# A change to a kernel

A Trainium2 kernel in raw Bass. Each change is traced through the code before it is run; then its result is given, and at the end why.

## The inputs

From the reference program:

~~~python
kernel_name = 'mk_xattn_ffn_d1_seqx_r8_1d4a5e'
~~~

The reference program's inputs, by name, type and shape:

~~~text
x: float32 [4, 256, 128]
ctx_768: float32 [4, 512, 96]
L0_xattn_Wq: float32 [128, 1024]
L0_xattn_Wk: float32 [96, 1024]
L0_xattn_Wv: float32 [96, 1024]
L0_xattn_Wo: float32 [1024, 128]
L0_xattn_bo: float32 [128]
L0_ffn_router_w: float32 [8, 128]
L0_ffn_router_b: float32 [8]
L0_ffn_w1: float32 [8, 128, 512]
L0_ffn_b1: float32 [8, 512]
L0_ffn_w2: float32 [8, 512, 128]
L0_ffn_b2: float32 [8, 128]
L0_ffn_gamma: float32 [128]
L0_ffn_beta: float32 [128]
~~~

## The kernel

This version passes the check below.

~~~python
from contextlib import ExitStack
import concourse.bass as bass
from concourse import mybir
ALU = mybir.AluOpType
ACT = mybir.ActivationFunctionType
F32 = mybir.dt.float32
F32R = mybir.dt.float32r
AX_X = mybir.AxisListType.X
EPS = 1e-5
def xattn_ffn_kernel(nc, x, ctxT, Wq, Wk, Wv, Wo, bo, w1, b1T, w2, b2, gamma, beta, out):
    P = 128
    N, D = x.shape
    C, NKB = ctxT.shape
    INNER = Wq.shape[1]
    DH = 64
    H = INNER // DH
    F = w1.shape[1]
    B = 4
    NQ, NK = N // B, NKB // B
    PAIRS = H // 2
    UNITS = B * PAIRS
    QT, KT, TT = NQ // P, NK // P, NQ // P
    NT = N // P
    FC = F // P
    LN_GROUPS = ((0, 2), (2, 6), (6, 8))
    HALF = INNER // 2
    SCALE = DH ** -0.5
    assert D == P and NK == 512 and QT == 2 and KT == 4 and FC == 4 and PAIRS == 8 and C <= P
    with ExitStack() as ctx:
        def sb(name, shape, dt=F32):
            return ctx.enter_context(nc.sbuf_tensor(name, shape, dt))
        def bank(name):
            return ctx.enter_context(nc.psum_tensor(name, [P, 512], F32))
        def sem(name):
            return ctx.enter_context(nc.semaphore(name))
        x_sb = sb("x_sb", [P, NT, D])
        wq_sb = sb("wq_sb", [D, INNER])
        wk_sb = sb("wk_sb", [C, INNER])
        ctx_sb = sb("ctx_sb", [C, NKB])
        wv_sb = sb("wv_sb", [C, INNER])
        wo_sb = sb("wo_sb", [P, PAIRS, D])
        w1_sb = sb("w1_sb", [D, F])
        w2_sb = sb("w2_sb", [P, FC, D])
        b1_sb = sb("b1_sb", [P, FC])
        rows = sb("rows", [P, 4, D])
        bo_b, b2_b, gamma_b, beta_b = (rows[:, k, :] for k in range(4))
        ctx_hi, ctx_lo = sb("ctx_hi", [C, NKB], F32R), sb("ctx_lo", [C, NKB], F32R)
        wv_hi, wv_lo = sb("wv_hi", [C, INNER], F32R), sb("wv_lo", [C, INNER], F32R)
        wq_hi, wq_lo = sb("wq_hi", [D, INNER], F32R), sb("wq_lo", [D, INNER], F32R)
        wk_hi, wk_lo = sb("wk_hi", [C, INNER], F32R), sb("wk_lo", [C, INNER], F32R)
        xnT_hi, xnT_lo = sb("xnT_hi", [D, N], F32R), sb("xnT_lo", [D, N], F32R)
        q_hh = sb("q_hh", [P, 2, 2, NQ], F32R)
        k_hl = sb("k_hl", [P, 2, 2, NK], F32R)
        q_lo = sb("q_lo", [P, 2, NQ], F32R)
        cv_hi = [sb(f"cv_hi{h}", [C, NK], F32R) for h in range(2)]
        cv_lo = [sb(f"cv_lo{h}", [C, NK], F32R) for h in range(2)]
        ident = sb("ident", [P, P])
        xn = sb("xn", [P, NT, D])
        values = sb("values", [P, KT, INNER])
        probs = sb("probs", [P, 4, NK])
        probsT = sb("probsT", [P, 2, 2, KT, NQ])
        negmax = sb("negmax", [P, 2, 4])
        den = sb("den", [P, 2, 4])
        rden = sb("rden", [P, 2, 4])
        attnT = sb("attnT", [P, 2, NQ])
        neghalf, eps = sb("neghalf", [P, NT]), sb("eps", [P, NT])
        st1, mv1 = sb("st1", [P, NT, 6]), sb("mv1", [P, NT, 2])
        ve1, rs1 = sb("ve1", [P, NT]), sb("rs1", [P, NT])
        st2, mv2 = sb("st2", [P, TT, 6]), sb("mv2", [P, TT, 2])
        ve2, rs2 = sb("ve2", [P, TT]), sb("rs2", [P, TT])
        st3, mv3 = sb("st3", [P, TT, 6]), sb("mv3", [P, TT, 2])
        ve3, rs3 = sb("ve3", [P, TT]), sb("rs3", [P, TT])
        carrier2, carrier3 = sb("carrier2", [P, 1]), sb("carrier3", [P, 1])
        credits = sb("credits", [P, 4])
        xbo = sb("xbo", [P, NT, D])
        x2 = sb("x2", [P, TT, D])
        x2b = sb("x2b", [P, TT, D])
        t_sb = sb("t_sb", [P, TT, D])
        tb2 = sb("tb2", [P, TT, D])
        tT = sb("tT", [D, NQ])
        hid = sb("hid", [P, FC, NQ])
        y_sb = sb("y_sb", [P, TT, D])
        yg = sb("yg", [P, TT, D])
        out_sb = sb("out_sb", [P, NT, D])
        score_bank = [bank(f"score_bank{i}") for i in range(2)]
        ptr_bank = bank("ptr_bank")
        pv_bank = bank("pv_bank")
        q_bank, k_bank = bank("q_bank"), bank("k_bank")
        v_bank = bank("v_bank")
        tail_bank = (*score_bank, q_bank, k_bank)
        wo_bank = bank("wo_bank")
        ld_x0, ld_x1, ld_wq, ld_wk, ld_wv = sem("ld_x0"), sem("ld_x1"), sem("ld_wq"), sem("ld_wk"), sem("ld_wv")
        ld_ctx0, ld_ctx1 = sem("ld_ctx0"), sem("ld_ctx1")
        ld_wo, ld_ffn, ld_rows = sem("ld_wo"), sem("ld_ffn"), sem("ld_rows")
        ld_cv = [sem("ld_cv0"), sem("ld_cv1")]
        consts_made = sem("consts_made")
        ctx_hi_made, ctx_lo_made = sem("ctx_hi_made"), sem("ctx_lo_made")
        ctx_rest = sem("ctx_rest")
        wk_hi_made, wk_lo_made = sem("wk_hi_made"), sem("wk_lo_made")
        wq_hi_made, wq_lo_made = sem("wq_hi_made"), sem("wq_lo_made")
        wv_hi_made, wv_lo_made = sem("wv_hi_made"), sem("wv_lo_made")
        w_rest = sem("w_rest")
        ln1_stats, ln1_aggr, ln1_eps, ln1_rstd = sem("ln1_stats"), sem("ln1_aggr"), sem("ln1_eps"), sem("ln1_rstd")
        xn_made, xT_done, xT_hi_made, xT_lo_made = sem("xn_made"), sem("xT_done"), sem("xT_hi_made"), sem("xT_lo_made")
        xbo_made = sem("xbo_made")
        q_done, q_hi_made, q_lo_made = sem("q_done"), sem("q_hi_made"), sem("q_lo_made")
        q_doubled = [sem("q_doubled0"), sem("q_doubled1")]
        k_done, k_hi_made, k_lo_made = sem("k_done"), sem("k_hi_made"), sem("k_lo_made")
        v_done, v_kept = sem("v_done"), sem("v_kept")
        scored, maxed, exped = sem("scored"), sem("maxed"), sem("exped")
        rden_made, normed, transposed = sem("rden_made"), sem("normed"), sem("transposed")
        ptr_kept = sem("ptr_kept")
        pv_done, attn_kept, wo_done = sem("pv_done"), sem("attn_kept"), sem("wo_done")
        ln2_stats, ln2_aggr, ln2_eps, ln2_rstd = (sem(s) for s in ("ln2_stats", "ln2_aggr", "ln2_eps", "ln2_rstd"))
        t_made, tb2_made = sem("t_made"), sem("tb2_made")
        ffn_done = sem("ffn_done")
        ffn_kept = sem("ffn_kept")
        y_made, ln3_stats, ln3_aggr, ln3_eps, ln3_rstd = (sem(s) for s in ("y_made", "ln3_stats", "ln3_aggr", "ln3_eps", "ln3_rstd"))
        wo_kept = sem("wo_kept")
        x2b_made, yg_made = sem("x2b_made"), sem("yg_made")
        out_made, stored = sem("out_made"), sem("stored")
        tail_hid = sem("tail_hid")
        tail_relu = [sem("tail_relu_act"), sem("tail_relu_dve")]
        def cols(b, n):
            return slice(b * n, b * n + n) if isinstance(b, int) else bass.ds(b * n, n)
        def after(b):
            return nc.s_assert_within(b + 1, 1, B - 1,
                                      skip_runtime_bounds_check_because="used only where b < B - 1")
        def before(b):
            return (b * (B - 1)) // B
        def when(eng, holds, cond, emit):
            if holds:
                emit()
            else:
                with eng.If(cond()):
                    emit()
        block = ctx.enter_context(nc.Block())
        @block.sync
        def _(sp):
            xt = x.rearrange("(t p) d -> p t d", p=P)
            sp.dma_start(x_sb[:, 0:TT, :], xt[:, 0:TT, :]).then_inc(ld_x0, 16)
            sp.dma_start(wk_sb[:, :], Wk).then_inc(ld_wk, 16)
            sp.dma_start(wv_sb[:, :], Wv).then_inc(ld_wv, 16)
            sp.dma_start(x_sb[:, TT:NT, :], xt[:, TT:NT, :]).then_inc(ld_x1, 16)
            def double_queries(u, par):
                sp.wait_ge(q_hi_made, u + 1)
                for h in range(2):
                    src, dst = slice(h * DH, h * DH + DH), slice(DH - h * DH, P - h * DH)
                    sp.dma_start(q_hh[dst, par, h, :].bitcast(F32), q_hh[src, par, h, :].bitcast(F32)).then_inc(q_doubled[par], 16)
            def move_context(half, bb):
                for dst, src in ((cv_hi[half], ctx_hi), (cv_lo[half], ctx_lo)):
                    sp.dma_start(dst[:, :].bitcast(F32), src[:, cols(bb, NK)].bitcast(F32)).then_inc(ld_cv[half], 16)
            double_queries(0, 0)
            double_queries(1, 1)
            for k, row in enumerate((bo, b2, gamma, beta)):
                sp.dma_start(rows[:, k, :], row.partition_broadcast(P)).then_inc(ld_rows, 16)
            sp.wait_ge(ctx_hi_made, 1)
            sp.wait_ge(ctx_lo_made, 1)
            move_context(1, 0)
            sp.dma_start(w1_sb[:, :], w1).then_inc(ld_ffn, 16)
            sp.dma_start(w2_sb[:, :, :], w2.rearrange("(c p) d -> p c d", p=P)).then_inc(ld_ffn, 16)
            sp.dma_start(b1_sb[:, :], b1T).then_inc(ld_ffn, 16)
            def store(fb):
                sp.dma_start(out[cols(fb, NQ), :].rearrange("(t p) d -> p t d", p=P),
                             out_sb[:, cols(fb, TT), :]).then_inc(stored, 16)
            with sp.Fori(0, B) as b:
                for p in range(PAIRS):
                    when(sp, p < PAIRS - 2, lambda: b < B - 1,
                         lambda: double_queries(b * PAIRS + p + 2, p % 2))
                    if p == 2:
                        with sp.If(b < B - 1):
                            sp.wait_ge(ctx_rest, b * 2 + 2)
                            sp.wait_ge(v_done, b * 8 + 4)
                            move_context(0, after(b))
                    if p == 4:
                        with sp.If(b < B - 1):
                            sp.wait_ge(v_done, b * 8 + 8)
                            move_context(1, after(b))
                    if p == 1:
                        with sp.If(b > 1):
                            sp.wait_ge(out_made, before(b) * TT + 1)
                            store(before(before(b)))
            sp.wait_ge(out_made, (B - 1) * TT + 1)
            store(B - 2)
            for t in range((B - 1) * TT, NT):
                sp.wait_ge(out_made, t + 2)
                sp.dma_start(out[t * P:t * P + P, :], out_sb[:, t, :]).then_inc(stored, 16)
            sp.wait_ge(stored, 16 * (B - 1 + TT))
        @block.gpsimd
        def _(pool):
            nc.gpsimd.memset(ident[:, :], 0.0).then_inc(consts_made, 1)
            nc.gpsimd.memset(neghalf[:, :], -0.5).then_inc(consts_made, 1)
            nc.gpsimd.memset(eps[:, :], EPS).then_inc(consts_made, 1)
            pool.wait_ge(consts_made, 3)
            nc.gpsimd.affine_select(out=ident[:, :], in_=ident[:, :], compare_op=ALU.not_equal, fill=1.0,
                                    base=0, pattern=[[-1, P]], channel_multiplier=1).then_inc(consts_made, 1)
            def rstd1(g):
                tiles = slice(*LN_GROUPS[g])
                pool.wait_ge(ln1_aggr, tiles.stop)
                nc.gpsimd.tensor_tensor(ve1[:, tiles], mv1[:, tiles, 1], eps[:, tiles], ALU.add).then_inc(ln1_eps, 1)
                pool.wait_ge(ln1_eps, g + 1)
                nc.gpsimd.tensor_tensor(rs1[:, tiles], ve1[:, tiles], neghalf[:, tiles], ALU.pow).then_inc(ln1_rstd, 1)
            def split(hi, lo, full, s_made, base):
                nc.gpsimd.tensor_copy(hi, full).then_inc(s_made, 1)
                pool.wait_ge(s_made, base + 1)
                nc.gpsimd.tensor_tensor(lo, full, hi.bitcast(F32), ALU.subtract).then_inc(s_made, 1)
            rstd1(0)
            upper = slice(HALF, INNER)
            pool.wait_ge(ld_wv, 16)
            split(wv_hi[:, upper], wv_lo[:, upper], wv_sb[:, upper], w_rest, 0)
            rstd1(1)
            rstd1(2)
            pool.wait_ge(ld_wk, 16)
            split(wk_hi[:, upper], wk_lo[:, upper], wk_sb[:, upper], w_rest, 2)
            pool.wait_ge(ld_wq, 16)
            split(wq_hi[:, upper], wq_lo[:, upper], wq_sb[:, upper], w_rest, 4)
            pool.wait_ge(ld_ctx1, 16)
            for b in range(1, B):
                c = cols(b, NK)
                split(ctx_hi[:, c], ctx_lo[:, c], ctx_sb[:, c], ctx_rest, 2 * b - 2)
            pool.wait_ge(ld_rows, 4 * 16)
            pool.wait_ge(ld_x0, 16)
            pool.wait_ge(ld_x1, 16)
            nc.gpsimd.tensor_tensor(xbo[:, :, :], x_sb[:, :, :],
                                    bo_b.unsqueeze(1).to_broadcast([P, NT, D]), ALU.add).then_inc(xbo_made, 1)
            def per_tile(row):
                return row.unsqueeze(1).to_broadcast([P, TT, D])
            with pool.Fori(0, B) as b:
                pool.wait_ge(ln2_aggr, b * TT + TT)
                nc.gpsimd.tensor_tensor(ve2[:, :], mv2[:, :, 1], eps[:, 0:TT], ALU.add).then_inc(ln2_eps, 1)
                pool.wait_ge(ln2_eps, b + 1)
                nc.gpsimd.tensor_tensor(rs2[:, :], ve2[:, :], neghalf[:, 0:TT], ALU.pow).then_inc(ln2_rstd, 1)
                nc.gpsimd.tensor_tensor(x2b[:, :, :], x2[:, :, :], per_tile(beta_b), ALU.add).then_inc(x2b_made, 1)
                pool.wait_ge(t_made, b * TT + TT)
                nc.gpsimd.tensor_tensor(tb2[:, :, :], t_sb[:, :, :], per_tile(b2_b), ALU.add).then_inc(tb2_made, 1)
                pool.wait_ge(ln3_aggr, b * TT + TT)
                nc.gpsimd.tensor_tensor(ve3[:, :], mv3[:, :, 1], eps[:, 0:TT], ALU.add).then_inc(ln3_eps, 1)
                pool.wait_ge(ln3_eps, b + 1)
                nc.gpsimd.tensor_tensor(rs3[:, :], ve3[:, :], neghalf[:, 0:TT], ALU.pow).then_inc(ln3_rstd, 1)
        @block.scalar
        def _(act):
            act.dma_start(ctx_sb[:, 0:NK], ctxT[:, 0:NK]).then_inc(ld_ctx0, 16)
            act.dma_start(wq_sb[:, :], Wq).then_inc(ld_wq, 16)
            act.dma_start(ctx_sb[:, NK:NKB], ctxT[:, NK:NKB]).then_inc(ld_ctx1, 16)
            act.dma_start(wo_sb[:, :, :], Wo.rearrange("(q p) d -> p q d", p=P)).then_inc(ld_wo, 16)
            def keep_xT_hi(g, src):
                lo, hi = LN_GROUPS[g]
                act.wait_ge(xT_done, g + 1)
                nc.scalar.activation(xnT_hi[:, lo * P:hi * P], src[:, 0:(hi - lo) * P], ACT.Copy).then_inc(xT_hi_made, 1)
            def keep_q_hi(u, par, src=q_bank):
                act.wait_ge(q_done, u + 1)
                for h in range(2):
                    r = slice(h * DH, h * DH + DH)
                    ins = nc.scalar.activation(q_hh[r, par, h, :], src[r, 0:NQ], ACT.Copy, scale=SCALE)
                ins.then_inc(q_hi_made, 1)
            def keep_k_hi(u, par, src=k_bank):
                act.wait_ge(k_done, u + 1)
                for h in range(2):
                    r = slice(h * DH, h * DH + DH)
                    ins = nc.scalar.activation(k_hl[r, par, h, :], src[r, :], ACT.Copy)
                ins.then_inc(k_hi_made, 1)
            def keep_values(n, half, kt, src=v_bank):
                act.wait_ge(v_done, n + 1)
                nc.scalar.activation(values[:, kt, half * HALF:half * HALF + HALF], src[:, :],
                                     ACT.Copy).then_inc(v_kept, 1)
            def exp_tile(n, par, i):
                act.wait_ge(maxed, n + 1)
                nc.scalar.activation(probs[:, i, :], score_bank[i % 2][:, :], ACT.Exp, bias=negmax[:, par, i:i + 1],
                                     accum_out=den[:, par, i:i + 1]).then_inc(exped, 1)
            def keep_transposed(n, par, i):
                h, qt = i // QT, i % QT
                act.wait_ge(transposed, n + 1)
                nc.scalar.activation(probsT[:, par, h, :, qt * P:qt * P + P],
                                     ptr_bank[:, :].rearrange("k (t q) -> k t q", t=KT),
                                     ACT.Copy).then_inc(ptr_kept, 1)
            def keep_tT(fb):
                act.wait_ge(ffn_done, fb * 4 + 1)
                nc.scalar.activation(tT[:, :], v_bank[:, 0:NQ], ACT.Copy).then_inc(ffn_kept, 1)
            def keep_hidden(fb, k):
                act.wait_ge(ffn_done, fb * 4 + 2 + k)
                for j in range(2):
                    c = 2 * k + j
                    ins = nc.scalar.activation(hid[:, c, :], v_bank[:, j * NQ:j * NQ + NQ], ACT.Relu,
                                               bias=b1_sb[:, c:c + 1])
                ins.then_inc(ffn_kept, 1)
            def high_half(hi, full, s_loaded, s_made):
                act.wait_ge(s_loaded, 16)
                nc.scalar.activation(hi, full, ACT.Copy).then_inc(s_made, 1)
            high_half(ctx_hi[:, 0:NK], ctx_sb[:, 0:NK], ld_ctx0, ctx_hi_made)
            high_half(wk_hi[:, 0:HALF], wk_sb[:, 0:HALF], ld_wk, wk_hi_made)
            high_half(wq_hi[:, 0:HALF], wq_sb[:, 0:HALF], ld_wq, wq_hi_made)
            high_half(wv_hi[:, 0:HALF], wv_sb[:, 0:HALF], ld_wv, wv_hi_made)
            keep_k_hi(0, 0, k_bank)
            keep_xT_hi(0, ptr_bank)
            keep_q_hi(0, 0)
            keep_k_hi(1, 1, score_bank[1])
            keep_q_hi(1, 1, wo_bank)
            exp_tile(0, 0, 0)
            keep_values(0, 0, 0)
            keep_values(1, 0, 1, pv_bank)
            exp_tile(1, 0, 1)
            keep_xT_hi(1, pv_bank)
            exp_tile(2, 0, 2)
            keep_values(2, 0, 2, ptr_bank)
            exp_tile(3, 0, 3)
            keep_xT_hi(2, wo_bank)
            keep_values(3, 0, 3)
            act.wait_ge(ld_ffn, 3 * 16)
            with act.Fori(0, B) as b:
                for p in range(PAIRS):
                    par, nxt = p % 2, (p + 1) % 2
                    n = b * (4 * PAIRS) + 4 * p
                    for i in range(4):
                        keep_transposed(n + i, par, i)
                        when(act, p < PAIRS - 1, lambda: b < B - 1, lambda: exp_tile(n + 4 + i, nxt, i))
                        if i == 0:
                            when(act, p < PAIRS - 2, lambda: b < B - 1,
                                 lambda: keep_q_hi(b * PAIRS + p + 2, par))
                        if i == 1:
                            when(act, p < PAIRS - 2, lambda: b < B - 1,
                                 lambda: keep_k_hi(b * PAIRS + p + 2, par))
                            if p == 3:
                                when(act, False, lambda: b > 0, lambda: keep_tT(before(b)))
                            if p in (4, 5):
                                when(act, False, lambda: b > 0, lambda: keep_hidden(before(b), p - 4))
                    when(act, p < 4, lambda: b < B - 1,
                         lambda: keep_values(b * 8 + 4 + p, 1 if p < 4 else 0, p % 4))
            keep_tT(B - 1)
            for c in range(0, FC, 2):
                act.wait_ge(tail_hid, c + 1)
                nc.scalar.activation(hid[:, c, :], tail_bank[c][:, 0:NQ], ACT.Relu,
                                     bias=b1_sb[:, c:c + 1]).then_inc(tail_relu[0], 1)
        @block.vector
        def _(dve):
            def stats(st, mv, src, tiles, s_stats, s_aggr, base, carrier=None):
                for k, t in enumerate(tiles):
                    nc.vector.bn_stats(st[:, t, :], src[:, t, :]).then_inc(s_stats, 1)
                for k, t in enumerate(tiles):
                    if isinstance(base, int):
                        dve.wait_ge(s_stats, base + k + 1)
                    elif k == 0:
                        dve.wait_ge(s_stats, base + len(tiles))
                        nc.vector.memset(carrier[:, :], 0.0)
                    nc.vector.bn_aggr(mv[:, t, :], st[:, t, :]).then_inc(s_aggr, 1)
            def apply_norm(dst, src, mv, rs, t, s_made):
                nc.vector.tensor_scalar(dst[:, t, :], src[:, t, :], mv[:, t, 0:1], rs[:, t:t + 1],
                                        ALU.subtract, ALU.mult).then_inc(s_made, 1)
            def low_half(lo, full, hi, s_made):
                nc.vector.tensor_tensor(lo, full, hi.bitcast(F32), ALU.subtract).then_inc(s_made, 1)
            def keep_xT_lo(g, src):
                lo, hi = LN_GROUPS[g]
                dve.wait_ge(xT_hi_made, g + 1)
                low_half(xnT_lo[:, lo * P:hi * P], src[:, 0:(hi - lo) * P], xnT_hi[:, lo * P:hi * P], xT_lo_made)
            def keep_q_lo(u, par, src=q_bank):
                dve.wait_ge(q_hi_made, u + 1)
                for h in range(2):
                    r = slice(h * DH, h * DH + DH)
                    ins = nc.vector.scalar_tensor_tensor(out=q_lo[r, par, :], in0=src[r, 0:NQ], scalar=SCALE,
                                                         in1=q_hh[r, par, h, :].bitcast(F32),
                                                         op0=ALU.mult, op1=ALU.subtract)
                ins.then_inc(q_lo_made, 1)
            def keep_k_lo(u, par, src=k_bank):
                dve.wait_ge(k_hi_made, u + 1)
                for h in range(2):
                    r, across = slice(h * DH, h * DH + DH), slice(DH - h * DH, P - h * DH)
                    ins = nc.vector.tensor_tensor(k_hl[across, par, h, :], src[r, :],
                                                  k_hl[r, par, h, :].bitcast(F32), ALU.subtract)
                ins.then_inc(k_lo_made, 1)
            def row_max(n, par, i):
                dve.wait_ge(scored, n + 1)
                nc.vector.tensor_reduce(negmax[:, par, i:i + 1], score_bank[i % 2][:, :], AX_X, ALU.max,
                                        negate=True).then_inc(maxed, 1)
            def row_rden(n, par, i):
                dve.wait_ge(exped, n + 1)
                nc.vector.reciprocal(rden[:, par, i:i + 1], den[:, par, i:i + 1]).then_inc(rden_made, 1)
            def row_norm(n, par, i):
                dve.wait_ge(rden_made, n + 1)
                nc.vector.tensor_scalar(probs[:, i, :], probs[:, i, :], rden[:, par, i:i + 1], None,
                                        ALU.mult).then_inc(normed, 1)
            def keep_attn(u, par):
                dve.wait_ge(pv_done, u + 1)
                nc.vector.tensor_copy(attnT[:, par, :], pv_bank[:, 0:NQ]).then_inc(attn_kept, 1)
            def residual(fb):
                dve.wait_ge(wo_done, fb * PAIRS + PAIRS)
                dve.wait_ge(xbo_made, 1)
                dve.wait_ge(out_made, fb * TT + 1)
                xr = xbo[:, 2 * fb:2 * fb + TT, :] if isinstance(fb, int) else xbo[:, bass.ds(fb * TT, TT), :]
                nc.vector.tensor_tensor(x2[:, :, :], wo_bank[:, 0:NQ].rearrange("p (t d) -> p t d", t=TT), xr,
                                        ALU.add).then_inc(wo_kept, 1)
                dve.wait_ge(wo_kept, fb + 2)
                stats(st2, mv2, x2, range(TT), ln2_stats, ln2_aggr, fb * TT, carrier2)
            def norm2(fb):
                dve.wait_ge(ln2_rstd, fb + 1)
                for t in range(TT):
                    apply_norm(t_sb, x2, mv2, rs2, t, t_made)
            def finish_y(fb, done):
                dve.wait_ge(ffn_done, done)
                dve.wait_ge(tb2_made, fb + 1)
                nc.vector.tensor_tensor(y_sb[:, :, :], v_bank[:, 0:NQ].rearrange("p (t d) -> p t d", t=TT),
                                        tb2[:, :, :], ALU.add).then_inc(ffn_kept, 1)
            def y_stats(fb, kept):
                dve.wait_ge(ffn_kept, kept)
                stats(st3, mv3, y_sb, range(TT), ln3_stats, ln3_aggr, fb * TT, carrier3)
            def last_sum(fb):
                dve.wait_ge(ln3_rstd, fb + 1)
                for t in range(TT):
                    nc.vector.scalar_tensor_tensor(out=yg[:, t, :], in0=y_sb[:, t, :], scalar=mv3[:, t, 0:1],
                                                   in1=gamma_b, op0=ALU.subtract, op1=ALU.mult).then_inc(yg_made, 1)
                dve.wait_ge(x2b_made, fb + 1)
                for t in range(TT):
                    dve.wait_ge(yg_made, fb * TT + t + 1)
                    o = out_sb[:, fb * TT + t, :] if isinstance(fb, int) else \
                        out_sb[:, bass.ds(fb * TT + t, 1), :].rearrange("p t d -> p (t d)")
                    nc.vector.scalar_tensor_tensor(out=o, in0=yg[:, t, :], scalar=rs3[:, t:t + 1],
                                                   in1=x2b[:, t, :], op0=ALU.mult, op1=ALU.add).then_inc(out_made, 1)
            nc.vector.memset(credits[:, 0:1], 0.0).then_inc(ffn_kept, 4)
            nc.vector.memset(credits[:, 1:2], 0.0).then_inc(wo_kept, 1)
            nc.vector.memset(credits[:, 2:3], 0.0).then_inc(out_made, 1)
            nc.vector.memset(credits[:, 3:4], 0.0).then_inc(ptr_kept, 1)
            def stats1(g):
                stats(st1, mv1, x_sb, range(*LN_GROUPS[g]), ln1_stats, ln1_aggr, LN_GROUPS[g][0])
            def norm1(g):
                dve.wait_ge(ln1_rstd, g + 1)
                for t in range(*LN_GROUPS[g]):
                    apply_norm(xn, x_sb, mv1, rs1, t, xn_made)
            dve.wait_ge(ld_x0, 16)
            stats1(0)
            dve.wait_ge(ctx_hi_made, 1)
            low_half(ctx_lo[:, 0:NK], ctx_sb[:, 0:NK], ctx_hi[:, 0:NK], ctx_lo_made)
            dve.wait_ge(wk_hi_made, 1)
            low_half(wk_lo[:, 0:HALF], wk_sb[:, 0:HALF], wk_hi[:, 0:HALF], wk_lo_made)
            norm1(0)
            dve.wait_ge(wq_hi_made, 1)
            low_half(wq_lo[:, 0:HALF], wq_sb[:, 0:HALF], wq_hi[:, 0:HALF], wq_lo_made)
            keep_k_lo(0, 0, k_bank)
            keep_xT_lo(0, ptr_bank)
            dve.wait_ge(wv_hi_made, 1)
            low_half(wv_lo[:, 0:HALF], wv_sb[:, 0:HALF], wv_hi[:, 0:HALF], wv_lo_made)
            keep_q_lo(0, 0)
            keep_k_lo(1, 1, score_bank[1])
            dve.wait_ge(ld_x1, 16)
            stats1(1)
            keep_q_lo(1, 1, wo_bank)
            row_max(0, 0, 0)
            norm1(1)
            row_rden(0, 0, 0)
            row_max(1, 0, 1)
            row_norm(0, 0, 0)
            stats1(2)
            row_rden(1, 0, 1)
            row_max(2, 0, 2)
            row_norm(1, 0, 1)
            keep_xT_lo(1, pv_bank)
            norm1(2)
            row_rden(2, 0, 2)
            row_max(3, 0, 3)
            row_norm(2, 0, 2)
            keep_xT_lo(2, wo_bank)
            with dve.Fori(0, B) as b:
                for p in range(PAIRS):
                    par, nxt = p % 2, (p + 1) % 2
                    n = b * (4 * PAIRS) + 4 * p
                    for i in range(4):
                        if i == 0:
                            row_rden(n + 3, par, 3)
                        if i == 3:
                            when(dve, p > 0, lambda: b > 0, lambda: keep_attn(b * PAIRS + p - 1, nxt))
                        def sums_and_max():
                            if i:
                                row_rden(n + 4 + i - 1, nxt, i - 1)
                            row_max(n + 4 + i, nxt, i)
                        when(dve, p < PAIRS - 1, lambda: b < B - 1, sums_and_max)
                        if i == 1:
                            when(dve, p < PAIRS - 2, lambda: b < B - 1,
                                 lambda: keep_q_lo(b * PAIRS + p + 2, par))
                        if i == 2:
                            when(dve, p < PAIRS - 2, lambda: b < B - 1,
                                 lambda: keep_k_lo(b * PAIRS + p + 2, par))
                        if i == 0:
                            row_norm(n + 3, par, 3)
                        else:
                            when(dve, p < PAIRS - 1, lambda: b < B - 1,
                                 lambda: row_norm(n + 4 + i - 1, nxt, i - 1))
                        if i == 2 and p == 1:
                            when(dve, False, lambda: b > 0, lambda: residual(before(b)))
                        if i == 0 and p == 2:
                            when(dve, False, lambda: b > 0, lambda: norm2(before(b)))
                        if i == 2 and p == 6:
                            when(dve, False, lambda: b > 0, lambda: finish_y(before(b), before(b) * 4 + 4))
                        if i == 3 and p == 6:
                            when(dve, False, lambda: b > 0, lambda: y_stats(before(b), before(b) * 4 + 8))
                        if i == 1 and p == 7:
                            when(dve, False, lambda: b > 0, lambda: last_sum(before(b)))
            keep_attn(UNITS - 1, 1)
            residual(B - 1)
            norm2(B - 1)
            for c in range(1, FC, 2):
                dve.wait_ge(tail_hid, c + 1)
                nc.vector.tensor_scalar(hid[:, c, :], tail_bank[c][:, 0:NQ], b1_sb[:, c:c + 1], 0.0,
                                        ALU.add, ALU.max).then_inc(tail_relu[1], 1)
            finish_y(B - 1, (B - 1) * 4 + 2)
            y_stats(B - 1, B * 4 + 2)
            last_sum(B - 1)
        @block.tensor
        def _(pe):
            def three(dst, w, m, start=True):
                (w_hi, w_lo), (m_hi, m_lo) = w, m
                nc.tensor.matmul(dst, w_hi, m_hi, start=start, stop=False)
                nc.tensor.matmul(dst, w_hi, m_lo, start=False, stop=False)
                return nc.tensor.matmul(dst, w_lo, m_hi, start=False, stop=True)
            def transpose_x(g, dst):
                lo, hi = LN_GROUPS[g]
                pe.wait_ge(xn_made, hi)
                for t in range(lo, hi):
                    ins = nc.tensor.transpose(dst[:, (t - lo) * P:(t - lo) * P + P], xn[:, t, :], ident[:, :])
                ins.then_inc(xT_done, 1)
            def project_q(p, bb, dst=q_bank):
                c = slice(p * P, p * P + P)
                three(dst[:, 0:NQ], (wq_hi[:, c], wq_lo[:, c]),
                      (xnT_hi[:, cols(bb, NQ)], xnT_lo[:, cols(bb, NQ)])).then_inc(q_done, 1)
            def project_k(p, bb, dst=k_bank):
                c = slice(p * P, p * P + P)
                three(dst[:, :], (wk_hi[:, c], wk_lo[:, c]),
                      (ctx_hi[:, cols(bb, NK)], ctx_lo[:, cols(bb, NK)])).then_inc(k_done, 1)
            def value_piece(chi, clo, half, kt, dst=v_bank):
                k, c = slice(kt * P, kt * P + P), slice(half * HALF, half * HALF + HALF)
                three(dst[:, :], (chi[:, k], clo[:, k]), (wv_hi[:, c], wv_lo[:, c])).then_inc(v_done, 1)
            def score(par, i):
                h, qt = i // QT, i % QT
                q, r = slice(qt * P, qt * P + P), slice(h * DH, h * DH + DH)
                nc.tensor.matmul(score_bank[i % 2][:, :], q_hh[:, par, h, q], k_hl[:, par, h, :], start=True, stop=False)
                nc.tensor.matmul(score_bank[i % 2][:, :], q_lo[r, par, q], k_hl[r, par, h, :],
                                 start=False, stop=True).then_inc(scored, 1)
            def transpose_probs(i):
                for kt in range(KT):
                    ins = nc.tensor.transpose(ptr_bank[:, kt * P:kt * P + P], probs[:, i, kt * P:kt * P + P],
                                              ident[:, :])
                ins.then_inc(transposed, 1)
            def times_values(p, par, key_tiles):
                for kt in key_tiles:
                    for h in range(2):
                        c = (2 * p + h) * DH
                        ins = nc.tensor.matmul(pv_bank[h * DH:h * DH + DH, 0:NQ], values[:, kt, c:c + DH],
                                               probsT[:, par, h, kt, :], start=(kt == 0), stop=(kt == KT - 1))
                if kt == KT - 1:
                    ins.then_inc(pv_done, 1)
            def out_project(p, par):
                for t in range(TT):
                    ins = nc.tensor.matmul(wo_bank[:, t * D:t * D + D], attnT[:, par, t * P:t * P + P],
                                           wo_sb[:, p, :], start=(p == 0 and t == 0), stop=(p == PAIRS - 1),
                                           skip_group_check=True)
                ins.then_inc(wo_done, 1)
            def ffn_piece(k, fb):
                if k == 0:
                    pe.wait_ge(t_made, fb * TT + TT)
                    for t in range(TT):
                        ins = nc.tensor.transpose(v_bank[:, t * P:t * P + P], t_sb[:, t, :], ident[:, :])
                elif k < 3:
                    pe.wait_ge(ffn_kept, fb * 4 + 4 + k)
                    for j in range(2):
                        c = 2 * (k - 1) + j
                        ins = nc.tensor.matmul(v_bank[:, j * NQ:j * NQ + NQ], w1_sb[:, c * P:c * P + P], tT[:, :],
                                               start=True, stop=True)
                else:
                    pe.wait_ge(ffn_kept, fb * 4 + 4 + 3)
                    for t in range(TT):
                        for c in range(FC):
                            ins = nc.tensor.matmul(v_bank[:, t * D:t * D + D], hid[:, c, t * P:t * P + P],
                                                   w2_sb[:, c, :], start=(c == 0), stop=(c == FC - 1))
                ins.then_inc(ffn_done, 1)
            pe.wait_ge(ctx_lo_made, 1)
            pe.wait_ge(wk_lo_made, 1)
            project_k(0, 0)
            project_k(1, 0, score_bank[1])
            pe.wait_ge(consts_made, 4)
            transpose_x(0, ptr_bank)
            pe.wait_ge(wq_lo_made, 1)
            pe.wait_ge(xT_lo_made, 1)
            project_q(0, 0)
            project_q(1, 0, wo_bank)
            pe.wait_ge(wv_lo_made, 1)
            value_piece(ctx_hi, ctx_lo, 0, 0)
            value_piece(ctx_hi, ctx_lo, 0, 1, pv_bank)
            pe.wait_ge(q_lo_made, 1)
            pe.wait_ge(k_lo_made, 1)
            pe.wait_ge(q_doubled[0], 32)
            score(0, 0)
            value_piece(ctx_hi, ctx_lo, 0, 2, ptr_bank)
            pe.wait_ge(k_lo_made, 2)
            score(0, 1)
            pe.wait_ge(v_kept, 1)
            value_piece(ctx_hi, ctx_lo, 0, 3)
            pe.wait_ge(v_kept, 2)
            transpose_x(1, pv_bank)
            pe.wait_ge(exped, 1)
            score(0, 2)
            pe.wait_ge(exped, 2)
            score(0, 3)
            pe.wait_ge(q_lo_made, 2)
            transpose_x(2, wo_bank)
            pe.wait_ge(xT_lo_made, 3)
            pe.wait_ge(ld_wo, 16)
            pe.wait_ge(ld_ffn, 3 * 16)
            pe.wait_ge(v_kept, 3)
            with pe.Fori(0, B) as b:
                for p in range(PAIRS):
                    par, nxt = p % 2, (p + 1) % 2
                    u = b * PAIRS + p
                    n = b * (4 * PAIRS) + 4 * p
                    for i in range(4):
                        def next_score():
                            pe.wait_ge(exped, n + i + 3)
                            if i == 0:
                                pe.wait_ge(q_lo_made, u + 2)
                                pe.wait_ge(k_lo_made, u + 2)
                                pe.wait_ge(q_doubled[nxt], b * (32 * PAIRS // 2) + 32 * ((p + 1) // 2 + 1))
                            score(nxt, i)
                        when(pe, p < PAIRS - 1, lambda: b < B - 1, next_score)
                        pe.wait_ge(normed, n + i + 1)
                        pe.wait_ge(ptr_kept, n + i + 1)
                        transpose_probs(i)
                        if i == 0:
                            def next_queries():
                                if p == 2:
                                    pe.wait_ge(w_rest, 6)
                                project_q((p + 2) % PAIRS, b if p < PAIRS - 2 else after(b))
                            when(pe, p < PAIRS - 2, lambda: b < B - 1, next_queries)
                            def out_project_before():
                                pe.wait_ge(attn_kept, before(b) * PAIRS + PAIRS - 1 if p == 0 else u - 1)
                                if p == 2:
                                    pe.wait_ge(wo_kept, b + 1)
                                out_project((p - 2) % PAIRS, par)
                            when(pe, p > 1, lambda: b > 0, out_project_before)
                            def prev_values():
                                if p in (1, 5):
                                    pe.wait_ge(v_kept, b * 8 + 4 + p - 1)
                                times_values((p - 1) % PAIRS, nxt, range(0, KT // 2))
                            when(pe, p > 0, lambda: b > 0, prev_values)
                        if i == 1:
                            def next_keys():
                                if p == 6:
                                    pe.wait_ge(ctx_rest, b * 2 + 2)
                                project_k((p + 2) % PAIRS, b if p < PAIRS - 2 else after(b))
                            when(pe, p < PAIRS - 2, lambda: b < B - 1, next_keys)
                            def next_ffn_piece():
                                when(pe, p < 5, lambda: b < B - 1, lambda: pe.wait_ge(v_kept, b * 8 + 4 + p))
                                ffn_piece(p - 3, before(b))
                            if 3 <= p <= 6:
                                when(pe, False, lambda: b > 0, next_ffn_piece)
                        if i == 2:
                            when(pe, p > 0, lambda: b > 0,
                                 lambda: times_values((p - 1) % PAIRS, nxt, range(KT // 2, KT)))
                        if i == 3:
                            def next_value_piece():
                                pe.wait_ge(v_kept, b * 8 + 4 + p)
                                if 3 <= p <= 6:
                                    pe.wait_ge(ffn_kept, b * 4 + p - 2)
                                if p == 0:
                                    pe.wait_ge(w_rest, 2)
                                half = 1 if p < 4 else 0
                                pe.wait_ge(ld_cv[half], (b + 1) * 32)
                                value_piece(cv_hi[half], cv_lo[half], half, p % 4)
                            when(pe, p < 4, lambda: b < B - 1, next_value_piece)
            pe.wait_ge(ptr_kept, UNITS * 4 + 1)
            pe.wait_ge(attn_kept, UNITS - 1)
            out_project(PAIRS - 2, 0)
            times_values(PAIRS - 1, 1, range(KT))
            pe.wait_ge(attn_kept, UNITS)
            out_project(PAIRS - 1, 1)
            ffn_piece(0, B - 1)
            pe.wait_ge(ffn_kept, B * 4 + 1)
            for c in range(FC):
                nc.tensor.matmul(tail_bank[c][:, 0:NQ], w1_sb[:, c * P:c * P + P], tT[:, :],
                                 start=True, stop=True).then_inc(tail_hid, 1)
            for c in range(FC):
                pe.wait_ge(tail_relu[c % 2], c // 2 + 1)
                for t in range(TT):
                    ins = nc.tensor.matmul(v_bank[:, t * D:t * D + D], hid[:, c, t * P:t * P + P], w2_sb[:, c, :],
                                           start=(c == 0 and t == 0), stop=(c == FC - 1), skip_group_check=True)
            ins.then_inc(ffn_done, 1)
def kernel(x, ctx_768, L0_xattn_Wq, L0_xattn_Wk, L0_xattn_Wv, L0_xattn_Wo, L0_xattn_bo,
           L0_ffn_router_w, L0_ffn_router_b, L0_ffn_w1, L0_ffn_b1, L0_ffn_w2, L0_ffn_b2,
           L0_ffn_gamma, L0_ffn_beta):
    import numpy as np
    import concourse.bacc as bacc
    from concourse.bass_utils import run_bass_kernel_spmd
    B, NQ, D = x.shape
    C = ctx_768.shape[2]
    P = 128
    arrays = {
        "x": np.asarray(x).reshape(B * NQ, D),
        "ctxT": np.asarray(ctx_768).transpose(2, 0, 1).reshape(C, -1),
        "Wq": np.asarray(L0_xattn_Wq),
        "Wk": np.asarray(L0_xattn_Wk),
        "Wv": np.asarray(L0_xattn_Wv),
        "Wo": np.asarray(L0_xattn_Wo),
        "bo": np.asarray(L0_xattn_bo),
        "w1": np.asarray(L0_ffn_w1)[0],
        "b1T": np.asarray(L0_ffn_b1)[0].reshape(-1, P).T,
        "w2": np.asarray(L0_ffn_w2)[0],
        "b2": np.asarray(L0_ffn_b2)[0],
        "gamma": np.asarray(L0_ffn_gamma),
        "beta": np.asarray(L0_ffn_beta),
    }
    arrays = {f"in_{k}": np.ascontiguousarray(v) for k, v in arrays.items()}
    nc = bacc.Bacc("TRN2", target_bir_lowering=False, num_devices=1)
    args = [nc.dram_tensor(k, v.shape, mybir.dt.from_np(v.dtype), kind="ExternalInput").ap()
            for k, v in arrays.items()]
    args.append(nc.dram_tensor("out", (B * NQ, D), F32, kind="ExternalOutput").ap())
    xattn_ffn_kernel(nc, *args)
    r = run_bass_kernel_spmd(nc, [arrays], core_ids=[0])
    return r.results[0]["out"].reshape(B, NQ, D)
~~~

## The check

Each version is built for the chip and then run in the instruction-level simulator with its race detector on. The run must end, and the outputs must be finite and agree with the reference within bounds. A version can fail by a data race, a semaphore race, a deadlock, NaN or inf, wrong values, a read of memory that it has not written, or a refusal by the build. The simulator fills memory that was never written with NaN and refuses most reads of bytes that still belong to an earlier tile. The race detector takes semaphore waits and drains, with what follows from them, as order. Queue order serves between TensorE's matmuls and transposes, except in the row-tile case below; on another engine it does not order a compute instruction's write after an earlier compute instruction's read, whatever the distance. It also counts as data races, when nothing orders them, two engines on one PSUM bank and 32-partition quadrant, reads included; two matmuls from different row tiles of one tiling mode into one bank and quadrant; and two Pool instructions in which different Q7 cores both read or both write the same 16 partitions, the cores being counted from each operand's start partition. A wait on an engine's compute instruction covers its earlier compute instructions. Most reads of SBUF or PSUM bytes last written under another tensor's name are refused, padding included.

## Change 1, to the kernel above

~~~diff
--- before.py
+++ after.py
@@ -22,7 +22,8 @@
     QT, KT, TT = NQ // P, NK // P, NQ // P
     NT = N // P
     FC = F // P
-    LN_GROUPS = ((0, 2), (2, 6), (6, 8))
+    LN_GROUPS = ((0, 2), (2, 8))
+    XT_GROUPS = ((0, 2), (2, 6), (6, 8))
     HALF = INNER // 2
     SCALE = DH ** -0.5
     assert D == P and NK == 512 and QT == 2 and KT == 4 and FC == 4 and PAIRS == 8 and C <= P
@@ -142,6 +143,7 @@
             sp.dma_start(wk_sb[:, :], Wk).then_inc(ld_wk, 16)
             sp.dma_start(wv_sb[:, :], Wv).then_inc(ld_wv, 16)
             sp.dma_start(x_sb[:, TT:NT, :], xt[:, TT:NT, :]).then_inc(ld_x1, 16)
+            sp.dma_start(ctx_sb[:, NK:NKB], ctxT[:, NK:NKB]).then_inc(ld_ctx1, 16)
             def double_queries(u, par):
                 sp.wait_ge(q_hi_made, u + 1)
                 for h in range(2):
@@ -150,13 +152,13 @@
             def move_context(half, bb):
                 for dst, src in ((cv_hi[half], ctx_hi), (cv_lo[half], ctx_lo)):
                     sp.dma_start(dst[:, :].bitcast(F32), src[:, cols(bb, NK)].bitcast(F32)).then_inc(ld_cv[half], 16)
-            double_queries(0, 0)
-            double_queries(1, 1)
-            for k, row in enumerate((bo, b2, gamma, beta)):
-                sp.dma_start(rows[:, k, :], row.partition_broadcast(P)).then_inc(ld_rows, 16)
             sp.wait_ge(ctx_hi_made, 1)
             sp.wait_ge(ctx_lo_made, 1)
             move_context(1, 0)
+            double_queries(1, 1)
+            sp.dma_start(wo_sb[:, :, :], Wo.rearrange("(q p) d -> p q d", p=P)).then_inc(ld_wo, 16)
+            for k, row in enumerate((bo, b2, gamma, beta)):
+                sp.dma_start(rows[:, k, :], row.partition_broadcast(P)).then_inc(ld_rows, 16)
             sp.dma_start(w1_sb[:, :], w1).then_inc(ld_ffn, 16)
             sp.dma_start(w2_sb[:, :, :], w2.rearrange("(c p) d -> p c d", p=P)).then_inc(ld_ffn, 16)
             sp.dma_start(b1_sb[:, :], b1T).then_inc(ld_ffn, 16)
@@ -205,11 +207,10 @@
                 pool.wait_ge(s_made, base + 1)
                 nc.gpsimd.tensor_tensor(lo, full, hi.bitcast(F32), ALU.subtract).then_inc(s_made, 1)
             rstd1(0)
+            rstd1(1)
             upper = slice(HALF, INNER)
             pool.wait_ge(ld_wv, 16)
             split(wv_hi[:, upper], wv_lo[:, upper], wv_sb[:, upper], w_rest, 0)
-            rstd1(1)
-            rstd1(2)
             pool.wait_ge(ld_wk, 16)
             split(wk_hi[:, upper], wk_lo[:, upper], wk_sb[:, upper], w_rest, 2)
             pool.wait_ge(ld_wq, 16)
@@ -241,10 +242,8 @@
         def _(act):
             act.dma_start(ctx_sb[:, 0:NK], ctxT[:, 0:NK]).then_inc(ld_ctx0, 16)
             act.dma_start(wq_sb[:, :], Wq).then_inc(ld_wq, 16)
-            act.dma_start(ctx_sb[:, NK:NKB], ctxT[:, NK:NKB]).then_inc(ld_ctx1, 16)
-            act.dma_start(wo_sb[:, :, :], Wo.rearrange("(q p) d -> p q d", p=P)).then_inc(ld_wo, 16)
             def keep_xT_hi(g, src):
-                lo, hi = LN_GROUPS[g]
+                lo, hi = XT_GROUPS[g]
                 act.wait_ge(xT_done, g + 1)
                 nc.scalar.activation(xnT_hi[:, lo * P:hi * P], src[:, 0:(hi - lo) * P], ACT.Copy).then_inc(xT_hi_made, 1)
             def keep_q_hi(u, par, src=q_bank):
@@ -277,6 +276,7 @@
                 act.wait_ge(ffn_done, fb * 4 + 1)
                 nc.scalar.activation(tT[:, :], v_bank[:, 0:NQ], ACT.Copy).then_inc(ffn_kept, 1)
             def keep_hidden(fb, k):
+                act.wait_ge(ld_ffn, 3 * 16)
                 act.wait_ge(ffn_done, fb * 4 + 2 + k)
                 for j in range(2):
                     c = 2 * k + j
@@ -290,22 +290,25 @@
             high_half(wk_hi[:, 0:HALF], wk_sb[:, 0:HALF], ld_wk, wk_hi_made)
             high_half(wq_hi[:, 0:HALF], wq_sb[:, 0:HALF], ld_wq, wq_hi_made)
             high_half(wv_hi[:, 0:HALF], wv_sb[:, 0:HALF], ld_wv, wv_hi_made)
-            keep_k_hi(0, 0, k_bank)
+            keep_k_hi(0, 0)
             keep_xT_hi(0, ptr_bank)
             keep_q_hi(0, 0)
+            for h in range(2):
+                r, across = slice(h * DH, h * DH + DH), slice(DH - h * DH, P - h * DH)
+                ins = nc.scalar.activation(q_hh[across, 0, h, :], q_bank[r, 0:NQ], ACT.Copy, scale=SCALE)
+            ins.then_inc(q_doubled[0], 32)
             keep_k_hi(1, 1, score_bank[1])
             keep_q_hi(1, 1, wo_bank)
             exp_tile(0, 0, 0)
             keep_values(0, 0, 0)
+            exp_tile(1, 0, 1)
             keep_values(1, 0, 1, pv_bank)
-            exp_tile(1, 0, 1)
-            keep_xT_hi(1, pv_bank)
             exp_tile(2, 0, 2)
             keep_values(2, 0, 2, ptr_bank)
             exp_tile(3, 0, 3)
+            keep_values(3, 0, 3)
+            keep_xT_hi(1, pv_bank)
             keep_xT_hi(2, wo_bank)
-            keep_values(3, 0, 3)
-            act.wait_ge(ld_ffn, 3 * 16)
             with act.Fori(0, B) as b:
                 for p in range(PAIRS):
                     par, nxt = p % 2, (p + 1) % 2
@@ -348,7 +351,7 @@
             def low_half(lo, full, hi, s_made):
                 nc.vector.tensor_tensor(lo, full, hi.bitcast(F32), ALU.subtract).then_inc(s_made, 1)
             def keep_xT_lo(g, src):
-                lo, hi = LN_GROUPS[g]
+                lo, hi = XT_GROUPS[g]
                 dve.wait_ge(xT_hi_made, g + 1)
                 low_half(xnT_lo[:, lo * P:hi * P], src[:, 0:(hi - lo) * P], xnT_hi[:, lo * P:hi * P], xT_lo_made)
             def keep_q_lo(u, par, src=q_bank):
@@ -432,29 +435,27 @@
             norm1(0)
             dve.wait_ge(wq_hi_made, 1)
             low_half(wq_lo[:, 0:HALF], wq_sb[:, 0:HALF], wq_hi[:, 0:HALF], wq_lo_made)
-            keep_k_lo(0, 0, k_bank)
             keep_xT_lo(0, ptr_bank)
+            keep_k_lo(0, 0)
             dve.wait_ge(wv_hi_made, 1)
             low_half(wv_lo[:, 0:HALF], wv_sb[:, 0:HALF], wv_hi[:, 0:HALF], wv_lo_made)
             keep_q_lo(0, 0)
             keep_k_lo(1, 1, score_bank[1])
+            keep_q_lo(1, 1, wo_bank)
+            row_max(0, 0, 0)
             dve.wait_ge(ld_x1, 16)
             stats1(1)
-            keep_q_lo(1, 1, wo_bank)
-            row_max(0, 0, 0)
-            norm1(1)
             row_rden(0, 0, 0)
             row_max(1, 0, 1)
             row_norm(0, 0, 0)
-            stats1(2)
             row_rden(1, 0, 1)
             row_max(2, 0, 2)
             row_norm(1, 0, 1)
-            keep_xT_lo(1, pv_bank)
-            norm1(2)
+            norm1(1)
             row_rden(2, 0, 2)
             row_max(3, 0, 3)
             row_norm(2, 0, 2)
+            keep_xT_lo(1, pv_bank)
             keep_xT_lo(2, wo_bank)
             with dve.Fori(0, B) as b:
                 for p in range(PAIRS):
@@ -509,7 +510,7 @@
                 nc.tensor.matmul(dst, w_hi, m_lo, start=False, stop=False)
                 return nc.tensor.matmul(dst, w_lo, m_hi, start=False, stop=True)
             def transpose_x(g, dst):
-                lo, hi = LN_GROUPS[g]
+                lo, hi = XT_GROUPS[g]
                 pe.wait_ge(xn_made, hi)
                 for t in range(lo, hi):
                     ins = nc.tensor.transpose(dst[:, (t - lo) * P:(t - lo) * P + P], xn[:, t, :], ident[:, :])
@@ -571,36 +572,32 @@
             pe.wait_ge(ctx_lo_made, 1)
             pe.wait_ge(wk_lo_made, 1)
             project_k(0, 0)
-            project_k(1, 0, score_bank[1])
             pe.wait_ge(consts_made, 4)
             transpose_x(0, ptr_bank)
+            project_k(1, 0, score_bank[1])
             pe.wait_ge(wq_lo_made, 1)
             pe.wait_ge(xT_lo_made, 1)
             project_q(0, 0)
             project_q(1, 0, wo_bank)
             pe.wait_ge(wv_lo_made, 1)
             value_piece(ctx_hi, ctx_lo, 0, 0)
-            value_piece(ctx_hi, ctx_lo, 0, 1, pv_bank)
             pe.wait_ge(q_lo_made, 1)
             pe.wait_ge(k_lo_made, 1)
             pe.wait_ge(q_doubled[0], 32)
             score(0, 0)
-            value_piece(ctx_hi, ctx_lo, 0, 2, ptr_bank)
+            value_piece(ctx_hi, ctx_lo, 0, 1, pv_bank)
             pe.wait_ge(k_lo_made, 2)
             score(0, 1)
-            pe.wait_ge(v_kept, 1)
-            value_piece(ctx_hi, ctx_lo, 0, 3)
-            pe.wait_ge(v_kept, 2)
-            transpose_x(1, pv_bank)
+            value_piece(ctx_hi, ctx_lo, 0, 2, ptr_bank)
             pe.wait_ge(exped, 1)
             score(0, 2)
             pe.wait_ge(exped, 2)
             score(0, 3)
+            pe.wait_ge(v_kept, 2)
+            value_piece(ctx_hi, ctx_lo, 0, 3)
+            transpose_x(1, pv_bank)
             pe.wait_ge(q_lo_made, 2)
             transpose_x(2, wo_bank)
-            pe.wait_ge(xT_lo_made, 3)
-            pe.wait_ge(ld_wo, 16)
-            pe.wait_ge(ld_ffn, 3 * 16)
             pe.wait_ge(v_kept, 3)
             with pe.Fori(0, B) as b:
                 for p in range(PAIRS):
@@ -632,6 +629,10 @@
                                 out_project((p - 2) % PAIRS, par)
                             when(pe, p > 1, lambda: b > 0, out_project_before)
                             def prev_values():
+                                if p == 1:
+                                    pe.wait_ge(xT_lo_made, len(XT_GROUPS))
+                                    pe.wait_ge(ld_wo, 16)
+                                    pe.wait_ge(ld_ffn, 3 * 16)
                                 if p in (1, 5):
                                     pe.wait_ge(v_kept, b * 8 + 4 + p - 1)
                                 times_values((p - 1) % PAIRS, nxt, range(0, KT // 2))
~~~

### Trace

1. The hunks in order.
- `LN_GROUPS` becomes two groups, (0,2) and (2,8); `XT_GROUPS` keeps the old three for the transposes.
- SP takes over the `ld_ctx1` load.
- SP drops `double_queries(0, 0)`; the order becomes `move_context(1, 0)`, `double_queries(1, 1)`, `Wo` (`ld_wo`), rows, FFN weights.
- Pool runs `rstd1(0)`, `rstd1(1)` first; `rstd1(2)` goes.
- ACT loses two DMAs; `keep_xT_hi` uses `XT_GROUPS`.
- `keep_hidden` gains `act.wait_ge(ld_ffn, 3 * 16)`.
- ACT prologue: two new activations read `q_bank[r, 0:NQ]` and write `q_hh[across, 0, h, :]`; the last does `then_inc(q_doubled[0], 32)`. `keep_values` and `keep_xT_hi` are reordered; the `ld_ffn` wait before the loop goes.
- `keep_xT_lo` uses `XT_GROUPS`.
- DVE prologue is reordered; `stats1(2)` and `norm1(2)` go.
- `transpose_x` uses `XT_GROUPS`.
- PE prologue is reordered; waits on `v_kept >= 1`, `xT_lo_made >= 3`, `ld_wo`, `ld_ffn` leave it.
- `prev_values` at `p == 1` takes the last three.

2. The new activations: bytes and legality. With DH = 64: h = 0 gives r = 0:64, across = 64:128; h = 1 gives r = 64:128, across = 0:64. They write `q_hh[64:128, 0, 0, :]` and `q_hh[0:64, 0, 1, :]`, the halves that `double_queries(0, 0)` filled. `keep_q_hi(0, 0)` writes the other halves, so `score(0, i)` finds all of `q_hh[:, 0, h, q]` written under that name. ScalarE may read PSUM; both operands take 64 partitions from dim 0. On input and output of an activation starting in different halves, the Trainium skill does not say. That stays an open possibility of refusal, not a finding.

3. The count on `q_doubled[0]`. Before, two DMAs gave 16 each, 32 in all; now one instruction gives 32. PE waits for 32 in the prologue. In the loop SP adds 32 at each even p (at p = 6 only while b < B - 1): `double_queries(2, 0)` at b = 0, p = 0 takes it to 64, and PE at p = 1 (nxt = 0) waits `32 * ((1 + 1) // 2 + 1)` = 64. The sums agree. Can the SP increments arrive before the ACT one? `double_queries(2, 0)` waits `q_hi_made >= 3`, given by `keep_q_hi(2, 0)` later on ACT; a wait on an engine's compute instruction covers its earlier compute instructions, so the 32 has landed first. One semaphore now takes increments from ACT and from DMAs, and an engine increment is larger than 1; `then_inc(ffn_kept, 4)` on a memset shows the builder accepts a larger count, and the mix is a second open point for the builder.

4. Who else touches `q_bank` while the new activations read it? The order on ACT:
- `keep_q_hi(0, 0)`: `act.wait_ge(q_done, 1)`, two reads of `q_bank`, `ins.then_inc(q_hi_made, 1)` on the second.
- New read, h = 0: `q_bank[0:64, 0:256]`, quadrants 0 and 1.
- New read, h = 1: `q_bank[64:128, 0:256]`, quadrants 2 and 3, increments `q_doubled[0]`.

On DVE, `keep_q_lo(0, 0)` has `src=q_bank`, waits `dve.wait_ge(q_hi_made, u + 1)` = 1, then reads `in0=src[r, 0:NQ]` for h = 0 and h = 1: the same bank, all four quadrants. `q_hi_made` reaches 1 before the new reads, so this wait covers neither.

5. Does an earlier DVE wait cover them? Before `keep_q_lo(0, 0)` DVE waits on `ld_x0`, `ln1_stats`, `ctx_hi_made >= 1`, `wk_hi_made`, `ln1_rstd >= 1`, `wq_hi_made`, `xT_hi_made >= 1`, `k_hi_made >= 1`, `wv_hi_made >= 1`. The ACT increments behind these come from the four `high_half` calls, `keep_k_hi(0, 0)` and `keep_xT_hi(0, ptr_bank)`, all standing before `keep_q_hi(0, 0)`. `ln1_rstd >= 1` comes from Pool's `rstd1(0)`, which follows only DVE's statistics. The first ACT increments after the new reads that DVE sees are `k_hi_made >= 2` in `keep_k_lo(1, 1, ...)`, one call too late. DVE never waits on `q_doubled[0]`.

6. The other direction: does ACT wait for DVE's reads first? Between `keep_q_hi(0, 0)` and the new loop there is no wait, and ACT never waits on `q_lo_made`. Its last wait, `q_done >= 1`, follows from PE's `xT_lo_made >= 1`, which is `keep_xT_lo(0, ptr_bank)`, two calls before `keep_q_lo(0, 0)`. So ScalarE's reads and VectorE's reads of `q_bank` are unordered. The Trainium skill, page "PSUM — Partial Sum Buffer", states that any two engines on one bank and quadrant collide, a ScalarE read against a VectorE read included, and the check counts such a pair as a data race. In the old code the doubling went by DMA from SBUF `q_hh`, and ACT's last read of `q_bank` carried `q_hi_made`. The pair exists on every schedule.

7. Is the point reached, or does a cycle come first? Pool now waits `ln1_aggr >= 8` in `rstd1(1)` before the `w_rest` splits. DVE's `stats1(1)` comes after `row_max(0, 0, 0)`, which needs `score(0, 0)`: `q_lo_made >= 1`, `k_lo_made >= 1`, `q_doubled[0] >= 32`, `wv_lo_made`. None depends on `w_rest`, first waited by PE in the loop at p = 0, i = 3. `stats` with base 2 waits `ln1_stats` 3 to 8 and gives `ln1_aggr` 8. `norm1(1)` brings `xn_made` to 8; `transpose_x(1)` needs 6 and `transpose_x(2)` needs 8, after `score(0, 3)`, which needs `exped >= 2`, reachable from `row_max(1, 0, 1)` before `norm1(1)`. `value_piece(..., 0, 3)` needs `v_kept >= 2`, and `keep_values(1, ...)` needs `v_done >= 2`, issued before `score(0, 1)`. `row_max(3, 0, 3)` needs only `scored >= 4`. The prologue runs through.

8. Remaining banks. `v_kept >= 2` covers the read of `v_bank` by `keep_values(0, ...)` and of `pv_bank` by `keep_values(1, ...)`, so the dropped `v_kept >= 1` is absorbed. `value_piece(..., 2, ptr_bank)` follows `xT_lo_made >= 1`. `score(0, 1)` follows `k_lo_made >= 2`. `transpose_x(2, wo_bank)` follows `q_lo_made >= 2`. The first loop write of `pv_bank` is `times_values` at p = 1, behind the moved `xT_lo_made >= 3`; the first of `wo_bank` is `out_project` at p = 2, later on PE, which also puts it behind `ld_wo`. `xnT` columns of batch 1 are first read at p = 6. The loop's `project_q(2, 0)` overwrites `q_bank` after `exped >= 3`, which covers the new ACT reads.

9. FFN weights. PE reads `w1_sb` and `w2_sb` from b = 1, after the wait at b = 0, p = 1. ACT reads `b1_sb` in `keep_hidden`, behind its new wait; the DVE tail read follows `tail_hid` from PE. These are closed by `pe.wait_ge(ld_ffn, 3 * 16)`.

10. Weighing. The certain fault is the unordered pair on `q_bank` from steps 4 to 6, early in the prologue. A refusal over the partition shift or the mixed semaphore would come earlier but is only possible. The forecast is a data race: ScalarE and VectorE on one PSUM bank and quadrant.

Verdict before the run: it fails with a data race (chance of passing: 4 in 100).

### Result

The version failed with a data race.

~~~text
PsumBankConflict: PSUM bank conflict (core 0): DVE READ(q_bank) and the earlier Activation READ(q_bank) both use PSUM bank 4, partitions 0-31, and nothing orders them: the earlier instruction is Activation instruction #12 and engine DVE is only synchronized with Activation instructions through #11.
Prior Instruction I-296 : ACT Activation out=[dt.float32r@q_hh_set+65536:[[1024, 64], [1, 256]]] in=[dt.float32@q_bank_set:[[512, 64], [1, 256]], 0, 0.125, 0] func=ActivationFunctionType.Copy 
Current Instruction I-757 : DVE TensorScalarPtr wait:S[q_hi_made]>=1 out=[dt.float32r@q_lo_set:[[512, 64], [1, 256]]] in=[dt.float32@q_bank_set:[[512, 64], [1, 256]], 0.125, dt.float32@q_hh_set:[[1024, 64], [1, 256]]] op0=AluOpType.mult reverse0=False op1=AluOpType.subtract reverse1=False apply_transpose=False is_tensor_scalar_addr=False is_scalar_tensor_tensor=True is_tensor_tensor_scan=False negate_second_output=False 
~~~

## Trying a fix

Steps 4 to 6 found this pair: Activation #12 is the new h = 0 copy, `in=q_bank`, `out=q_hh_set+65536`; `keep_q_lo(0, 0)` waits only `q_hi_made >= 1`, covering Activation through #11. A DVE wait on `q_doubled[0]`, given by the h = 1 copy, orders both copies before the reads.

~~~diff
--- before.py
+++ after.py
@@ -440,4 +440,5 @@
             dve.wait_ge(wv_hi_made, 1)
             low_half(wv_lo[:, 0:HALF], wv_sb[:, 0:HALF], wv_hi[:, 0:HALF], wv_lo_made)
+            dve.wait_ge(q_doubled[0], 32)
             keep_q_lo(0, 0)
             keep_k_lo(1, 1, score_bank[1])
~~~

The 32 comes from the second ACT copy, so both copies end before VectorE touches `q_bank`. ACT needs only `q_done >= 1` there, so no cycle arises. SP's first increments of `q_doubled[0]` follow `q_hi_made >= 3` and thus the counted 32, so the wait is not a semaphore race. The remaining prologue banks recount cleanly; a second fault hidden behind the first is the main risk. Chance of passing: 88 in 100.

The patched version passed the check.

The run confirms that the DVE wait on `q_doubled[0]` orders the pair; the patched version was not run on a chip. It cures the fault: both ScalarE copies end before `keep_q_lo(0, 0)` reads `q_bank`. It gives up only the overlap of the low-half reads with the copies. An ACT wait for `q_lo_made >= 1` before the copies would order the same pair the other way round.

## Why change 1 failed

The deciding rule, in the check and in the Trainium skill, "PSUM — Partial Sum Buffer": two engines must not use one bank and quadrant unordered, reads included. Before the change the increment sat on ScalarE's last read of the bank in that call, and the doubling was a DMA within SBUF. A chip would be harmed whenever the two engines' reads of one bank and quadrant overlap in time: that page reports `PSUM_COLLISION`, status 1004, and wrong data for colliding readers (not run for this kernel).

The trace in hindsight. Steps 4 to 6 decided it, and their finding holds. One count in step 6 is off: `keep_xT_lo(0, ptr_bank)` stands three calls before `keep_q_lo(0, 0)`, not two, with `keep_k_lo(0, 0)` and the `low_half` of `wv_lo` between them; the order that the step draws from it is unchanged.

Two doubts are settled for the build and the simulator: the activation whose output starts in the other partition half (step 2), and `q_doubled[0]` raised by 32 from ScalarE and later by DMAs (step 3). The failing version was built with both, and the patched version keeps both and passed; on a chip, not run. The patched version also keeps the reordered prologue and the moved waits, which bears out the conclusions of steps 7 to 9. No second fault showed.

To carry over. When a change adds an access to a PSUM bank after the instruction whose increment releases another engine's access to that bank, check that some wait orders the two wherever they share a 32-partition quadrant; read against read counts.
